# A change to a kernel

A Trainium2 kernel in raw Bass. Each change is traced through the code before it is run; then its result is given, and at the end why.

## The inputs

From the reference program:

~~~python
kernel_name = 'mk_audio_tower_d1_tok_aud1d512_r4_f5ffe8'
~~~

The reference program's inputs, by name, type and shape:

~~~text
x: float32 [64, 4000]
L0_attn_W_in: float32 [644, 128]
L0_attn_conv_w: float32 [384, 1, 4]
L0_attn_conv_b: float32 [384]
L0_attn_dt_bias: float32 [4]
L0_attn_A_log: float32 [4]
L0_attn_D: float32 [4]
L0_attn_norm_w: float32 [256]
L0_attn_W_out: float32 [128, 256]
L0_ffn_gate_w: float32 [128, 16]
L0_ffn_w1: float32 [16, 128, 512]
L0_ffn_b1: float32 [16, 512]
L0_ffn_w2: float32 [16, 512, 128]
L0_ffn_b2: float32 [16, 128]
L0_ffn_sw1: float32 [128, 512]
L0_ffn_sb1: float32 [512]
L0_ffn_sw2: float32 [512, 128]
L0_ffn_sb2: float32 [128]
~~~

## The kernel

This version passes the check below. Parts that the changes do not touch are left out, as marked.

~~~python
from contextlib import ExitStack
import numpy as np
import concourse.bass as bass
from concourse import mybir
F32 = mybir.dt.float32
F16 = mybir.dt.float16
BF16 = mybir.dt.bfloat16
I32 = mybir.dt.int32
U32 = mybir.dt.uint32
ALU = mybir.AluOpType
ACT = mybir.ActivationFunctionType
AX = mybir.AxisListType
B, S = 64, 33
HOP = 128
NBLK = S + 1
TOK = 3 * S
T = -(-B // 3)
PAIRS = T // 2
BANKS = -(-T // 4)
PAIR = 2 * TOK
NTOK = B * S
D, DIN, NST, NH, HD = 128, 256, 64, 4, 64
E, HID, HC = 16, 512, 4
CAP = NTOK // E
EPS = 1e-5
MAIN = 128
LEFT = CAP - MAIN
NL = E * LEFT
SLOTB = 16
SLOTA = -(-CAP // SLOTB)
ROW = D + E
GROUPS = 3
BIG = 4096.0
VALUE0 = T * TOK // 2
# ... lines 35 to 37 left out
BITS = 30
def program(nc, a):
    ctx = ExitStack()
    with ctx:
        def sb(name, shape, dt=F32):
            return ctx.enter_context(nc.sbuf_tensor(name, shape, dt))
        def sem(name):
            return ctx.enter_context(nc.semaphore(name))
        xT = sb("xT", [128, 2, T * TOK])
# ... lines 47 to 61 left out
        gate_w = sb("gate_w", [128, E])
        sw1 = sb("sw1", [128, HID])
        sw2 = sb("sw2", [128, HC, D])
        sb2 = sb("sb2", [TOK, D])
        biases = sb("biases", [128, HC + E * HC + E])
# ... lines 67 to 73 stand in the diff
            at += n
            return consts[:, at - n:at]
        same_e = const(128)
        below = const(128)
        bitf = const(32)
        iota16 = const(16)
        value = const(T)
        diag = const(8)
        earlier = const(NL)
        own_e = const(E)
# ... lines 84 to 90 stand in the diff
        o = sb("o", [TOK, T, D + 1])
        table = sb("table", [TOK, T, ROW])
        stats = sb("stats", [TOK, T, 6])
        small = sb("small", [TOK, 8, T])
        mean, rstd, s_sum, s_dif, s_sq, s_var, shift = (small[:, n, :] for n in range(7))
# ... lines 96 to 103 left out
        work = sb("work", [128, 7300])
        used = [0]
        def carve(p, *shape):
            n = int(np.prod(shape))
            used[0] += n
            assert used[0] <= 7300
            ap = work[0:p, used[0] - n:used[0]]
            names = "abcd"[:len(shape)]
            if len(shape) == 1:
                return ap
            return ap.rearrange(f"p ({' '.join(names)}) -> p {' '.join(names)}", **dict(zip(names[1:], shape[1:])))
# ... lines 115 to 117 left out
        tanhz = carve(128, 2, PAIR)
        xs = carve(128, 2, PAIR)
        bs = carve(NST, PAIR)
        cs = carve(NST, PAIR)
        tanhb = carve(128, PAIR)
        zs = carve(128, 2, PAIR)
        xrow = carve(TOK, 2, DIN)
        lmask = carve(TOK, 2, NH, TOK)
        gm = carve(TOK, 2, NH, TOK)
        yg = carve(128, 2, PAIR)
        ysq = carve(128, 2, PAIR)
        ysum = carve(128, PAIR)
        used[0] = 0
# ... lines 131 to 137 stand in the diff
        ye = uT[:, 0:E * CAP].rearrange("p (e c) -> p e c", e=E)
        mx = sb("mx", [TOK, T])
        den = sb("den", [TOK, T])
        rden = sb("rden", [TOK, T])
        ex = sb("ex", [TOK, T, E])
# ... lines 143 to 153 stand in the diff
        tot = sb("tot", [128, 6])
# ... lines 155 to 175 stand in the diff
        dup = sb("dup", [NL, 4])
        idx_s = sb("idx_s", [NL, 1], U32)
        sc_l = sb("sc_l", [NL, E + 1])
        yel = sb("yel", [128, NL])
        ps = ctx.enter_context(nc.psum_tensor("ps", [128, 8, 512], F32))
        psf = ps[:, :, :].rearrange("p b n -> p (b n)")
        x_ld = {c: sem(f"x_ld{c}") for c, _ in XCUT}
        ld = {n: sem("ld_" + n) for n in (
            "wtok", "w_in", "cols", "rows", "tri", "mask", "ident", "w_out", "gate", "sw1", "sw2",
            "sb2", "biases", "w1", "w2", "consts")}
        h_mm, h_sb, st_a = sem("h_mm"), sem("h_sb"), sem("st_a")
        var_ok, pow_ok, u_ok, uT_mm, uT_sb = sem("var_ok"), sem("pow_ok"), sem("u_ok"), sem("uT_mm"), sem("uT_sb")
        dt_mm, dtx_ok, log_ok, dec_ok, cum_mm, cum_ok = (sem(n) for n in (
            "dt_mm", "dtx_ok", "log_ok", "dec_ok", "cum_mm", "cum_ok"))
        v_step, a_step, p_step = sem("v_step"), sem("a_step"), sem("p_step")
        ua_ok, u2a_ok, shift_ok = sem("ua_ok"), sem("u2a_ok"), sem("shift_ok")
        prep_v, prep_p, exp_a_ok = sem("prep_v"), sem("prep_p"), sem("exp_a_ok")
        x_mm, bc_mm, z_mm, y_mm, seg_mm, xtr_mm, g_mm, o_mm = (sem(n) for n in (
            "x_mm", "bc_mm", "z_mm", "y_mm", "seg_mm", "xtr_mm", "g_mm", "o_mm"))
        raw_ok, taps, tanh_b, tanh_z, tanh_x, exp_ok, xrow_ok, o_sb = (sem(n) for n in (
            "raw_ok", "taps", "tanh_b", "tanh_z", "tanh_x", "exp_ok", "xrow_ok", "o_sb"))
        bc_ok, yd_ok, yg_ok, xs_ok, zs_ok, gm_ok, dec_p, ysq_ok = (sem(n) for n in (
            "bc_ok", "yd_ok", "yg_ok", "xs_ok", "zs_ok", "gm_ok", "dec_p", "ysq_ok"))
        tap_v, tap0_ok, sq_p, ms_ok, rms_ok, skip_ok, dtc_ok, ln_ok = (sem(n) for n in (
            "tap_v", "tap0_ok", "sq_p", "ms_ok", "rms_ok", "skip_ok", "dtc_ok", "ln_ok"))
        h2_ok, st2_ok, u2_ok, u2T_mm, u2T_sb, hb_ok = (sem(n) for n in (
            "h2_ok", "st2_ok", "u2_ok", "u2T_mm", "u2T_sb", "hb_ok"))
        lg_mm, sm_v, sm_a, prob_ok, pT_mm, pT_sb, tab_st = (sem(n) for n in (
            "lg_mm", "sm_v", "sm_a", "prob_ok", "pT_mm", "pT_sb", "tab_st"))
        cmp_ok, cnt_mm, srch_v, l1_mm, hid_ok, l2_mm, stg_ok, out_st = (sem(n) for n in (
            "cmp_ok", "cnt_mm", "srch_v", "l1_mm", "hid_ok", "l2_mm", "stg_ok", "out_st"))
# ... lines 207 to 219 stand in the diff
            return ap[:, bass.ds(t * TOK, n * TOK)]
        def pair(i):
            return not isinstance(i, int) or 0 <= i < PAIRS
        def ps_h(t, n=1):
            return psf[0:TOK, bass.ds(t * 128, n * 128)]
        XA, XB, BC = ps[:, 0, 0:PAIR], ps[:, 0, PAIR:2 * PAIR], ps[:, 1, 0:PAIR]
        Z = ps[:, 2, 0:2 * PAIR]
        SEG = [ps[0:TOK, 3 + j, 0:NH * TOK] for j in range(2)]
        G = [ps[0:TOK, 3 + j, NH * TOK:(NH + 1) * TOK] for j in range(2)]
        Y = ps[:, 5, 0:2 * PAIR].rearrange("p (c n) -> p c n", c=2)
        XR = ps[0:TOK, 6, :].rearrange("p (j c) -> p j c", j=2)
        O = ps[0:TOK, 7, 0:2 * (D + 1)].rearrange("p (j c) -> p j c", j=2)
        @block.sync
        def _(sp):
            for dst, name, key in (
# ... lines 235 to 241 left out
                if isinstance(name, int):
                    sp.dma_start(dst, a["xT"][:, :, name * TOK:key * TOK]).then_inc(x_ld[name], 16)
                    continue
                sp.dma_start(dst, a[name]).then_inc(ld[key], 16)
            sp.wait_ge(prob_ok, 2)
            sp.dma_start(table_dram.rearrange("(t p) c -> p t c", p=TOK), table[:, :, :]).then_inc(tab_st, 16)
            with sp.Fori(0, PAIRS // 2) as i:
                for q in range(2):
                    sp.wait_ge(stg_ok, 2 * i + q + 1)
                    sp.dma_start(out[bass.ds((2 * i + q) * PAIR, PAIR), :].rearrange("(j p) c -> p j c", p=TOK),
                                 stage[:, q, :, :]).then_inc(out_st[q], 16)
# ... lines 253 to 269 stand in the diff
                if pair(i + 1):
                    if pair(i):
                        pe.wait_ge(taps, 3 * i + 3)
                    for dst, c in ((XA, 256), (XB, 384)):
                        mm = pe.matmul(dst, w_in[:, c:c + 128], tile_of(uT, 2 * (i + 1), 2), start=True, stop=True)
                    mm.then_inc(x_mm, 1)
                    pe.matmul(BC, w_in[:, 512:640], tile_of(uT, 2 * (i + 1), 2), start=True, stop=True).then_inc(bc_mm, 1)
                if pair(i):
# ... lines 278 to 280 left out
                    for j in range(2):
# ... lines 282 to 285 left out
                        mm = pe.matmul(SEG[j], ident16[0:TOK, 0:TOK],
                                       mask[:, :].unsqueeze(1).broadcast_to([TOK, NH, TOK]),
                                       start=False, stop=True, skip_group_check=True)
                    mm.then_inc(seg_mm, 1)
                    pe.wait_ge(bc_ok, i + 1)
                    for j in range(2):
                        mm = pe.matmul(G[j], bs[:, j * TOK:(j + 1) * TOK], cs[:, j * TOK:(j + 1) * TOK],
                                       start=True, stop=True)
                    mm.then_inc(g_mm, 1)
                if pair(i - 1):
# ... lines 296 to 299 left out
                    for j in range(2):
                        for hh in range(NH):
                            mm = pe.matmul(Y[64 * (hh % 2):64 * (hh % 2) + 64, hh // 2, j * TOK:(j + 1) * TOK],
                                           xrow[:, j, hh * HD:(hh + 1) * HD], gm[:, j, hh, :], start=True, stop=True)
                    mm.then_inc(y_mm, 1)
                if pair(i):
                    pe.wait_ge(xs_ok, i + 1)
                    for j in range(2):
                        for c in range(2):
                            mm = pe.transpose(XR[:, j, c * 128:(c + 1) * 128], xs[:, c, j * TOK:(j + 1) * TOK],
                                              ident[:, :])
                    mm.then_inc(xtr_mm, 1)
                    if pair(i - 1):
                        pe.wait_ge(zs_ok, i)
                    for c in range(2):
                        mm = pe.matmul(Z[:, c * PAIR:(c + 1) * PAIR], w_in[:, c * 128:(c + 1) * 128],
                                       tile_of(uT, 2 * i, 2), start=True, stop=True)
                    mm.then_inc(z_mm, 1)
                if pair(i - 2):
# ... lines 319 to 322 left out
                    for j in range(2):
# ... lines 324 to 326 left out
                        mm = pe.matmul(O[:, j, D:D + 1], ysum[:, j * TOK:(j + 1) * TOK], share[:, :],
                                       start=True, stop=True)
                    mm.then_inc(o_mm, 1)
            pe.wait_ge(ld["wtok"], 16)
            for t in range(T):
                if t in x_ld:
                    pe.wait_ge(x_ld[t], 16)
                for half in range(2):
                    mm = pe.matmul(ps_h(t), xT[:, half, t * TOK:(t + 1) * TOK], wtok[:, half * D:(half + 1) * D],
                                   start=(half == 0), stop=(half == 1))
                mm.then_inc(h_mm, 1)
            pe.wait_ge(ld["ident"], 16)
# ... lines 339 to 345 left out
            for k, (t0, t1) in enumerate(NORM1):
                pe.wait_ge(h_sb, -(-t1 // 4))
                turn_tiles(t0, t1, u, u_ok, ua_ok, uT_mm)
                if k == 0:
                    pe.wait_ge(ld["w_in"], 16)
                    pe.wait_ge(uT_sb, 2)
                    block_mm(-1)
                for t in range(t0, t1):
                    pe.wait_ge(uT_sb, t // 4 + 1)
                    mm = pe.matmul(ps[0:TOK, 6, t * NH:(t + 1) * NH], tile_of(uT, t), w_in[:, 640:644],
                                   start=True, stop=True)
            mm.then_inc(dt_mm, 1)
            pe.wait_ge(ld["tri"], 16)
            pe.wait_ge(dec_ok, 1)
            pe.matmul(ps[0:TOK, 7, 0:T * NH], tri[:, :], decay, start=True, stop=True).then_inc(cum_mm, 1)
            pe.wait_ge(prep_v, 3)
            for i in range(3):
                block_mm(i)
            with pe.Fori(3, PAIRS - 1) as i:
# ... lines 365 to 377 stand in the diff
            mm.then_inc(lg_mm, 1)
            pe.wait_ge(prob_ok, 2)
            for g in range(GROUPS):
# ... lines 381 to 391 stand in the diff
                                   sw2[:, c, :], start=(c == 0), stop=(c == HC - 1))
# ... lines 393 to 430 stand in the diff
            pe.transpose(ps[:, 7, 0:NL], got[0:NL, E, 0:D], ident[0:NL, 0:NL]).then_inc(xe_mm, 1)
            def first(e):
                pe.wait_ge(got_ld[e], 16)
                if e:
                    pe.wait_ge(xe_sb, e)
                pe.transpose(ps[:, 6 + e % 2, 128 + 0:256], got[:, e, 0:D], ident[:, :]).then_inc(xe_mm, 1)
            def layer1(e):
# ... lines 438 to 441 left out
                for c in range(HC):
                    mm = pe.matmul(ps[:, b + c // 2, (c % 2) * CAP:(c % 2 + 1) * CAP], w1[:, e, c * 128:(c + 1) * 128],
                                   xe[:, e, :], start=True, stop=True)
                mm.then_inc(e1_mm, 1)
            def layer2(e):
# ... lines 447 to 449 left out
                for c in range(HC):
                    mm = pe.matmul(ps[:, 4 + e % 2, 0:CAP], w2[:, e, c * D:(c + 1) * D], hid[:, e % 2, c, 0:CAP],
                                   start=(c == 0), stop=(c == HC - 1))
                mm.then_inc(e2_mm, 1)
            def turn(e):
# ... lines 455 to 457 left out
                pe.transpose(ps[:, 4 + e % 2, 256:384], ye[:, e, 0:MAIN], ident[:, :]).then_inc(yt_mm, 1)
# ... lines 459 to 471 left out
            pe.transpose(ps[0:NL, 6, 0:D], yel[:, :], ident[:, :]).then_inc(yt_mm, 1)
            pe.wait_ge(dup_ok, 1)
            pe.wait_ge(left_ok, 1)
            pe.matmul(ps[0:NL, 6, 256:256 + D], eqm[:, :], yl[:, 0, :], start=True, stop=True).then_inc(left_mm, 1)
        @block.scalar
        def _(act):
            def block_act(i):
                if pair(i + 1):
                    act.wait_ge(x_mm, i + 2)
                    if pair(i):
                        act.wait_ge(xs_ok, i + 1)
                    for c in range(2):
                        tp = act.activation(conv[:, c, :], ps[:, 0, c * PAIR:(c + 1) * PAIR], ACT.Identity,
                                            scale=conv_w[:, 4 * c + 3:4 * c + 4], bias=conv_b[:, c:c + 1])
                    tp.then_inc(tap0_ok, 1)
                    act.wait_ge(bc_mm, i + 2)
                    act.activation(conv[:, 2, :], BC, ACT.Identity, scale=conv_w[:, 11:12], bias=conv_b[:, 2:3])\
                       .then_inc(tap0_ok, 1)
                if pair(i):
                    if isinstance(i, int) and i == 0:
                        act.wait_ge(cum_ok, 1)
                    act.wait_ge(g_mm, i + 1)
                    for j in range(2):
                        for hh in range(NH):
                            ex_ = act.activation(lmask[:, j, hh, :], SEG[j][:, hh * TOK:(hh + 1) * TOK], ACT.Exp,
                                                 bias=bias_s[:, bass.ds((2 * i + j) * NH + hh, 1)])
                    ex_.then_inc(exp_ok, 1)
                    act.wait_ge(xtr_mm, i + 1)
                    if pair(i - 1):
                        act.wait_ge(y_mm, i)
                    act.activation(xrow[:, :, :], XR, ACT.Copy).then_inc(xrow_ok, 1)
                    act.wait_ge(z_mm, i + 1)
                    act.activation(tanhz[:, :, :].rearrange("p c n -> p (c n)"), Z, ACT.Tanh, scale=0.5).then_inc(tanh_z, 1)
                if pair(i + 1):
                    act.wait_ge(taps, 3 * i + 6)
                    act.activation(tanhb[:, :], conv[:, 2, :], ACT.Tanh, scale=0.5).then_inc(tanh_b, 1)
                    act.activation(tanh3[:, 0:2, :], conv[:, 0:2, :], ACT.Tanh, scale=0.5).then_inc(tanh_x, 1)
                if pair(i - 2):
                    act.wait_ge(o_mm, i - 1)
                    act.activation(o[:, bass.ds(2 * (i - 2), 2), :], O, ACT.Copy).then_inc(o_sb, 1)
# ... lines 512 to 522 left out
            def keep_turned(g, turned, kept):
                n = min(4, T - 4 * g)
                act.wait_ge(turned, 4 * g + n)
                act.activation(tile_of(uT, 4 * g, n).rearrange("p (t c) -> p t c", t=n),
                               psf[:, g * 512:g * 512 + n * 128].rearrange("p (t c) -> p t c", t=n)[:, :, 0:TOK],
                               ACT.Copy).then_inc(kept, 1)
# ... lines 529 to 544 left out
            act.wait_ge(ld["cols"], 16)
            block_act(-1)
            act.wait_ge(ld["rows"], 16)
# ... lines 548 to 556 left out
            act.activation(tanhz[:, 0, 0:1], ident[:, 0:1], ACT.Tanh).then_inc(a_step, 1)
            act.wait_ge(a_step, 4)
            for i in range(3):
                block_act(i)
            with act.Fori(3, PAIRS - 1) as i:
# ... lines 562 to 572 stand in the diff
                keep_turned(g, u2T_mm, u2T_sb)
            act.wait_ge(sm_v, 1)
            act.activation(ex[:, :, :], prob[:, 0:T, :], ACT.Exp).then_inc(sm_a, 1)
            act.wait_ge(ld["biases"], 16)
            def gelu(p, q):
                act.wait_ge(l1_mm, p + 1)
                for c in range(HC):
                    g_ = act.activation(hid[:, q, c, :], ps[:, 2 * q + c // 2, (c % 2) * PAIR:(c % 2 + 1) * PAIR],
                                        ACT.Gelu_apprx_tanh, bias=sb1[:, c:c + 1])
                g_.then_inc(hid_ok, 1)
# ... lines 583 to 590 left out
            act.wait_ge(l2_mm, PAIRS)
            for e in range(E):
# ... lines 593 to 596 left out
                for c in range(HC):
                    g_ = act.activation(hid[:, e % 2, c, 0:CAP], ps[:, b + c // 2, (c % 2) * CAP:(c % 2 + 1) * CAP],
                                        ACT.Gelu_apprx_tanh, bias=b1[:, e * HC + c:e * HC + c + 1])
                g_.then_inc(e1_ok, 1)
        @block.gpsimd
        def _(pool):
            pool.memset(half_neg[:, :], -0.5).then_inc(p_step, 1)
            pool.memset(ones[:, :], 1.0).then_inc(prep_p, 1)
# ... lines 605 to 611 stand in the diff
                pool.tensor_tensor(rstd[:, t0:t1], s_var[:, t0:t1], half_neg[:, t0:t1], ALU.pow).then_inc(pow_ok, 1)
            pool.wait_ge(ld["ident"], 16)
            pool.tensor_copy(ident16[:, :], ident[:, :]).then_inc(prep_v, 1)
            root(1, *NORM1[0])
            pool.wait_ge(ld["mask"], 16)
# ... lines 617 to 619 left out
            pool.wait_ge(ld["cols"], 16)
            pool.wait_ge(ld["w_out"], 16)
            for c in range(2):
                wo = pool.tensor_scalar(w_out[:, c, :], w_out_raw[:, c, :], norm_w[:, c:c + 1], None, ALU.mult)
            wo.then_inc(prep_v, 1)
            pool.wait_ge(ld["rows"], 16)
            pool.tensor_tensor(d_eye[:, :, :], ident[0:TOK, 0:TOK].unsqueeze(1).broadcast_to([TOK, NH, TOK]),
                               d_row.unsqueeze(2).broadcast_to([TOK, NH, TOK]), ALU.mult).then_inc(p_step, 1)
# ... lines 628 to 633 left out
            def block_pool(i):
                if pair(i + 1) and pair(i):
                    pool.wait_ge(seg_mm, i + 1)
                    pair_decay(i + 1)
                if pair(i):
                    pool.wait_ge(gm_ok, i + 1)
                    for j in range(2):
                        sk = pool.tensor_tensor(gm[:, j, :, :], gm[:, j, :, :], d_eye[:, :, :], ALU.add)
                    sk.then_inc(skip_ok, 1)
                if pair(i - 2):
                    if isinstance(i, int) and i == 2:
                        pool.wait_ge(prep_p, 3)
                    pool.wait_ge(o_sb, i - 1)
                    ms, rs = (rms[:, k, bass.ds(2 * (i - 2), 2)] for k in range(2))
                    pool.tensor_tensor(ms, o[:, bass.ds(2 * (i - 2), 2), D], eps16[:, :], ALU.add)\
                        .then_inc(ms_ok, 1)
                    pool.wait_ge(ms_ok, i - 1)
                    pool.tensor_tensor(rs, ms, half_neg[:, 0:2], ALU.pow).then_inc(rms_ok, 1)
                if pair(i - 1):
                    pool.wait_ge(yg_ok, i)
                    pool.tensor_tensor(ysq[:, :, :], yg[:, :, :], yg[:, :, :], ALU.mult).then_inc(sq_p, 1)
                    pool.wait_ge(sq_p, i)
                    pool.tensor_tensor(ysum[:, :], ysq[:, 0, :], ysq[:, 1, :], ALU.add).then_inc(ysq_ok, 1)
            for i in range(3):
                block_pool(i)
# ... lines 659 to 678 stand in the diff
            pool.wait_ge(out_st[0], 16 * (PAIRS // 2 + 2))
            pool.wait_ge(out_st[1], 16 * (PAIRS // 2))
            for e in range(E):
                pool.wait_ge(ys_ok, e + 1)
                if e:
                    pool.wait_ge(added, 16 * e)
                pool.indirect_dma_start(out, bass.IndirectOffsetOnAxis(idx[:, e:e + 1], 0), ys[:, e % 4, :], None,
                                        compute_op=ALU.add).then_inc(added, 16)
            pool.wait_ge(left_ok, 2)
            pool.wait_ge(added, 16 * E)
            pool.indirect_dma_start(out, bass.IndirectOffsetOnAxis(idx_s[:, 0:1], 0), yl[:, 1, :], None,
                                    compute_op=ALU.add).then_inc(added, 16)
            pool.wait_ge(added, 16 * (E + 1))
        @block.vector
        def _(dve):
            done = [0]
            def chain(ins):
                done[0] += 1
                ins.then_inc(v_step, 1)
                dve.wait_ge(v_step, done[0])
            def block_dve(i):
                if pair(i + 1):
                    for n in range(1, 4):
                        for c in range(3):
# ... lines 703 to 708 left out
                            dve.scalar_tensor_tensor(dst[:, :, n:S], src[:, :, 0:S - n],
                                                     conv_w[:, 4 * c + 3 - n:4 * c + 4 - n], dst[:, :, n:S],
                                                     ALU.mult, ALU.add).then_inc(tap_v if n < 3 else taps, 1)
# ... lines 712 to 729 left out
                if pair(i - 1):
# ... lines 731 to 734 left out
                    dve.tensor_tensor(yg[:, :, :], Y, zs[:, :, :], ALU.mult).then_inc(yg_ok, 1)
                if pair(i - 3):
                    dve.wait_ge(rms_ok, i - 2)
                    for j in range(2):
                        dve.scalar_tensor_tensor(h[:, 2 * (i - 3) + j, :], o[:, 2 * (i - 3) + j, 0:D],
                                                 rms[:, 1, bass.ds(2 * (i - 3) + j, 1)], h[:, 2 * (i - 3) + j, :],
                                                 ALU.mult, ALU.add).then_inc(h2_ok, 1)
# ... lines 742 to 751 left out
            def variance(t0, t1):
# ... lines 753 to 760 left out
                dve.tensor_tensor(v_, q_, d_, ALU.add).then_inc(var_ok, 1)
            def normalise(k, t0, t1, src, dst, ok):
# ... lines 763 to 765 left out
                for t in range(t0, t1, 2):
                    dve.tensor_scalar(dst[:, t, 0:D], src[:, t, :], mean[:, t:t + 1], rstd[:, t:t + 1],
                                      ALU.subtract, ALU.mult).then_inc(ok, 1)
# ... lines 769 to 777 left out
            dve.wait_ge(ld["consts"], 16)
            dve.tensor_copy(bit_i[:, :], bitf)
            dve.wait_ge(ld["cols"], 16)
            block_dve(-1)
            dve.wait_ge(dt_mm, 1)
            dve.wait_ge(ld["rows"], 16)
            per_tile = lambda ap: ap.unsqueeze(1).broadcast_to([TOK, T, NH])
            tiles = lambda ap: ap.rearrange("p (t h) -> p t h", h=NH)
            dve.tensor_tensor(tiles(dt_x), tiles(ps[0:TOK, 6, 0:T * NH]), per_tile(dt_bias), ALU.add).then_inc(dtx_ok, 1)
# ... lines 787 to 792 left out
            dve.tensor_scalar(dt_c, dt, 1e-19, 0.25, ALU.max, ALU.mult).then_inc(dtc_ok, 1)
# ... lines 794 to 798 left out
            with dve.Fori(3, PAIRS - 1) as i:
                block_dve(i)
            block_dve(PAIRS - 1)
            dve.wait_ge(st2_ok, NORM2[0][1])
            variance(*NORM2[0])
            block_dve(PAIRS)
            normalise(4, *NORM2[0], h, table, u2_ok)
            block_dve(PAIRS + 1)
            block_dve(PAIRS + 2)
            dve.wait_ge(st2_ok, T)
# ... lines 809 to 815 stand in the diff
            dve.tensor_tensor(prob[:, 0:T, :], lg, over_e(mx[:, :]), ALU.subtract).then_inc(sm_v, 1)
            dve.wait_ge(sm_a, 1)
            chain(dve.tensor_reduce(den[:, :], ex[:, :, :], AX.X, ALU.add))
            chain(dve.reciprocal(rden[:, :], den[:, :]))
            dve.tensor_tensor(table[:, :, D:ROW], ex[:, :, :], over_e(rden[:, :]), ALU.mult).then_inc(prob_ok, 1)
            dve.wait_ge(sm_v, 1)
            chain(dve.tensor_tensor(prob[:, 0:T, :], ex[:, :, :], over_e(rden[:, :]), ALU.mult))
            dve.tensor_scalar(prob[:, T - 1, :], prob[:, T - 1, :], valid[0:TOK, :], invalid[0:TOK, :],
                              ALU.mult, ALU.add).then_inc(prob_ok, 1)
# ... lines 825 to 865 stand in the diff
            for k in range(2):
                for g in range(GROUPS):
                    sc_ = dve.tensor_tensor_scan(rank[:, k, g, :], ones[:, :], m6[:, k, g, :], 0.0, ALU.mult, ALU.add)
            chain(sc_)
# ... lines 870 to 877 stand in the diff
                for g in range(GROUPS):
                    st_ = dve.scalar_tensor_tensor(rank[:, k, g, :], rank[:, k, g, :], off[:, 3 * k + g:3 * k + g + 1],
                                                   m6[:, k, g, :], ALU.add, ALU.mult)
            dve.tensor_scalar(ge[:, :, :], ge[:, :, :], -BIG, BIG - 1, ALU.mult, ALU.add)
            chain(st_)
# ... lines 883 to 923 stand in the diff
                dve.wait_ge(xe_mm, e + 2)
                dve.tensor_copy(xe[:, e, 0:MAIN], ps[:, 6 + e % 2, 128:256]).then_inc(xe_sb, 1)
            def bias2(e):
                dve.wait_ge(e2_mm, e + 1)
                dve.tensor_scalar(ye[:, e, :], ps[:, 4 + e % 2, 0:CAP], b2[:, e:e + 1], None, ALU.add).then_inc(ye_ok, 1)
            def scale(e):
# ... lines 930 to 932 left out
                dve.tensor_scalar(ys[:, e % 4, :], ps[:, 4 + e % 2, 256:384], got[:, e, D + e:D + e + 1], None,
                                  ALU.mult).then_inc(ys_ok, 1)
# ... lines 935 to 944 left out
            dve.tensor_copy(yel[:, :].rearrange("p (e r) -> p e r", e=E), ye[:, :, MAIN:CAP]).then_inc(yel_ok, 1)
# ... lines 946 to 950 left out
            dve.tensor_scalar(yl[:, 0, :], ps[0:NL, 6, 0:D], sc_l[:, E:E + 1], None, ALU.mult).then_inc(left_ok, 1)
            dve.wait_ge(left_mm, 1)
            dve.tensor_copy(yl[:, 1, :], ps[0:NL, 6, 256:256 + D]).then_inc(left_ok, 1)
    return nc
def constants():
    n = np.arange(2 * HOP, dtype=np.float64) + 0.5
    mdct = np.sqrt(4.0 / HOP) * np.cos(np.outer(n + HOP / 2, np.pi / HOP * n[:HOP]))
    wtok = np.sin(np.pi * n / (2 * HOP))[:, None].astype(np.float32) * mdct.astype(np.float32)
    r = np.arange(TOK)
    seq = r[:, None] // S == r[None, :] // S
    tri = (seq & (r[:, None] <= r[None, :])).astype(np.float32)
    q = np.arange(128)
    same = (q[:, None] % E == q[None, :] % E)
    below = same & (q[:, None] // E < q[None, :] // E)
    ea, el = q // SLOTA, q // LEFT
    parts = [
        same, below,
        np.tile([2.0 ** (BITS - 1 - k) if k < BITS else 0.0 for k in range(32)], (128, 1)),
        np.tile(np.arange(16.0), (128, 1)),
        q[:, None] + TOK * np.arange(T)[None, :] - float(VALUE0),
# ... lines 971 to 977 stand in the diff
        "mask": np.where(tri > 0, 0.0, -1e30).astype(np.float32),
        "ident": np.eye(128, dtype=np.float32),
        "consts": np.concatenate([np.asarray(p, np.float32) for p in parts], axis=1),
    }
def layout(i):
    x = np.zeros((3 * T, NBLK * HOP), np.float32)
# ... lines 984 to 986 left out
    cols = np.concatenate([
        i["L0_attn_norm_w"].reshape(2, 128).T, conv_w, i["L0_attn_conv_b"].reshape(3, 128).T], axis=1)
    return {
# ... lines 990 to 992 left out
        "rows": np.tile(np.concatenate([i["L0_attn_dt_bias"], i["L0_attn_A_log"], i["L0_attn_D"]]), (TOK, 1)),
# ... lines 994 to 997 left out
        "sb2": np.tile(i["L0_ffn_sb2"], (TOK, 1)),
# ... lines 999 to 1014 left out
~~~

## The check

Each version is built for the chip and then run in the instruction-level simulator with its race detector on. The run must end, and the outputs must be finite and agree with the reference within bounds. A version can fail by a data race, a semaphore race, a deadlock, NaN or inf, wrong values, a read of memory that it has not written, or a refusal by the build. The simulator fills memory that was never written with NaN and refuses most reads of bytes that still belong to an earlier tile.

## Change 1, to the kernel above

~~~diff
--- before.py
+++ after.py
@@ -67,7 +67,7 @@
         sb1, b1, b2 = biases[:, 0:HC], biases[:, HC:HC + E * HC], biases[:, HC + E * HC:]
         w1 = sb("w1", [128, E, HID])
         w2 = sb("w2", [128, E, HC * D])
-        consts = sb("consts", [128, 256 + 32 + 16 + T + 8 + NL + E + 4])
+        consts = sb("consts", [128, 256 + 32 + 16 + T + 8 + NL + E + 4 + SLOTB + MAIN])
         at = 0
         def const(n):
             nonlocal at
@@ -84,7 +84,8 @@
         valid = const(1)
         invalid = const(1)
         dummy = const(1)
-        big = const(1)
+        last_a = const(1)
+        slide = const(SLOTB + MAIN)
         h = sb("h", [TOK, T, D])
         u = sb("u", [TOK, T, D])
         uT = sb("uT", [128, T * TOK])
@@ -131,7 +132,6 @@
         got = carve(128, E + 1, ROW)
         ys = carve(128, 4, D)
         yl = carve(NL, 2, D)
-        dg = carve(8 * SLOTA, 2, 8, SLOTB)
         hid = carve(128, 2, HC, PAIR)
         stage = carve(TOK, 2, 2, D)
         xe = xT[:, 0, 0:E * CAP].rearrange("p (e c) -> p e c", e=E)
@@ -143,11 +143,12 @@
         prob = sb("prob", [TOK, 8 * GROUPS, E])
         pse = sb("pse", [128, GROUPS, TOK])
         hits = sb("hits", [128, GROUPS, TOK])
-        cnt = sb("cnt", [128, 1])
+        cnt = sb("cnt", [128, 1], F16)
         bit_i = sb("bit_i", [128, 32], I32)
-        cur = sb("cur", [128, 1], I32)
         cand = sb("cand", [128, 1], I32)
-        step_i = sb("step_i", [128, 1], I32)
+        kept = sb("kept", [128, 1], I32)
+        drop = sb("drop", [128, 1], I32)
+        same16 = sb("same16", [128, 128], F16)
         m6 = sb("m6", [128, 2, GROUPS, TOK])
         ge = sb("ge", [128, GROUPS, TOK])
         rank = sb("rank", [128, 2, GROUPS, TOK])
@@ -155,21 +156,24 @@
         pre = sb("pre", [128, 6])
         off = sb("off", [128, 6])
         pos = sb("pos", [128, GROUPS, TOK])
-        pos_i = sb("pos_i", [TOK, T * E], I32)
-        pa_i = sb("pa_i", [TOK, T * E], I32)
-        pb_i = sb("pb_i", [TOK, T * E], I32)
-        pa_f = sb("pa_f", [TOK, T * E])
-        pb_f = sb("pb_f", [TOK, T * E])
+        pos_i = sb("pos_i", [TOK, E, T], I32)
+        pa_i = sb("pa_i", [TOK, E, T], I32)
+        pb_i = sb("pb_i", [TOK, E, T], I32)
+        pa_h = sb("pa_h", [TOK, E, T], F16)
+        pb_h = sb("pb_h", [TOK, E, T], F16)
+        iota_t = sb("iota_t", [TOK, SLOTB, T], F16)
+        value16 = sb("value16", [TOK, T], F16)
+        slide16 = sb("slide16", [128, SLOTB + MAIN], F16)
+        sel16 = sb("sel16", [128, NL], F16)
         hotV = o[:, :, :].rearrange("p t c -> p (t c)")[:, 0:T * E * SLOTA // 2].bitcast(F16)\
-            .rearrange("p (t e n) -> p t e n", e=E, n=SLOTA)
-        hotA = xT[0:TOK, 1, 0:T * E * SLOTA // 2].bitcast(F16).rearrange("p (t e n) -> p t e n", e=E, n=SLOTA)
-        hotB = u[:, :, :].rearrange("p t c -> p (t c)").bitcast(F16).rearrange("p (t e n) -> p t e n", e=E, n=SLOTB)
-        dsum = sb("dsum", [8 * SLOTA, 2, SLOTB])
-        lst = sb("lst", [8 * SLOTA, 2, SLOTB], U32)
+            .rearrange("p (e n t) -> p e n t", e=E, n=SLOTA)
+        hotA = xT[0:TOK, 1, 0:T * E * SLOTA // 2].bitcast(F16).rearrange("p (e n t) -> p e n t", e=E, n=SLOTA)
+        hotB = u[:, :, :].rearrange("p t c -> p (t c)").bitcast(F16).rearrange("p (e n t) -> p e n t", e=E, n=SLOTB)
+        dg = sb("dg", [8 * SLOTA, 2, 8, SLOTB], F16)
+        dgl = sb("dgl", [8 * SLOTA, NL], F16)
         idx = sb("idx", [128, E], U32)
         idx_l = sb("idx_l", [NL, 1], U32)
         idx_lf = sb("idx_lf", [NL, 1])
-        idx_row = sb("idx_row", [NL, NL], U32)
         idx_rowf = sb("idx_rowf", [NL, NL])
         eqm = sb("eqm", [NL, NL])
         eqe = sb("eqe", [NL, NL])
@@ -207,13 +211,12 @@
         out_st = [sem("out_st0"), sem("out_st1")]
         tot_ok, off_mm, pos_ok, posT_mm, hot_ok, lst_mm, lst_ok, lst_st = (sem(n) for n in (
             "tot_ok", "off_mm", "pos_ok", "posT_mm", "hot_ok", "lst_mm", "lst_ok", "lst_st"))
-        idx_ld = [sem(f"idx_ld{n}") for n in range(3)]
+        dg_ok, idx_mm, idx_ok = sem("dg_ok"), sem("idx_mm"), sem("idx_ok")
         got_ld = [sem(f"got_ld{n}") for n in range(E + 1)]
         xe_mm, xe_sb, e1_mm, e1_ok, e2_mm, ye_ok, yt_mm, ys_ok, added = (sem(n) for n in (
             "xe_mm", "xe_sb", "e1_mm", "e1_ok", "e2_mm", "ye_ok", "yt_mm", "ys_ok", "added"))
         yel_ok, left_ok, left_mm, dup_ok = sem("yel_ok"), sem("left_ok"), sem("left_mm"), sem("dup_ok")
         table_dram = nc.dram_tensor("table_dram", (T * TOK, ROW), F32).ap()
-        list_dram = nc.dram_tensor("list_dram", (E, SLOTA * SLOTB), U32).ap()
         out = a["out"]
         block = ctx.enter_context(nc.Block())
         def tile_of(ap, t, n=1):
@@ -253,17 +256,6 @@
             sp.wait_ge(stg_ok, PAIRS)
             sp.dma_start(out[(PAIRS - 1) * PAIR:NTOK - S, :], stage[:, 0, 0, :]).then_inc(out_st[0], 16)
             sp.dma_start(out[NTOK - S:NTOK, :], stage[0:S, 0, 1, :]).then_inc(out_st[0], 16)
-            sp.wait_ge(lst_ok, 1)
-            for half in range(2):
-                sp.dma_start(list_dram[8 * half:8 * half + 8, :].rearrange("e (a b) -> (e a) b", b=SLOTB),
-                             lst[:, half, :]).then_inc(lst_st, 16)
-            sp.wait_ge(lst_st, 32)
-            sp.dma_start(idx[:, :], list_dram[:, 0:MAIN].rearrange("e p -> p e"),
-                         allow_slow_non_contiguous=True).then_inc(idx_ld[0], 16)
-            sp.dma_start(idx_l[:, :], list_dram[:, MAIN:CAP].rearrange("e (r o) -> e r o", o=1)).then_inc(idx_ld[1], 16)
-            sp.dma_start(idx_row[:, :].rearrange("p (e r) -> p e r", e=E),
-                         list_dram[:, MAIN:CAP].rearrange("(o e) r -> o e r", o=1).broadcast_to([NL, E, LEFT])
-                         ).then_inc(idx_ld[2], 16)
         @block.tensor
         def _(pe):
             def block_mm(i):
@@ -365,13 +357,12 @@
                 block_mm(i)
             block_mm(PAIRS - 1)
             block_mm(PAIRS)
+            block_mm(PAIRS + 1)
             pe.wait_ge(ld["gate"], 16)
             pe.wait_ge(zs_ok, PAIRS)
             pe.wait_ge(yg_ok, PAIRS)
             for k, (t0, t1) in enumerate(NORM2):
                 turn_tiles(t0, t1, table, u2_ok, u2a_ok, u2T_mm)
-                if k == 0:
-                    block_mm(PAIRS + 1)
                 for t in range(t0 // 4 * 4, t1 if t1 == T else t1 // 4 * 4):
                     pe.wait_ge(u2T_sb, t // 4 + 1)
                     mm = pe.matmul(ps[0:TOK, 6, t * E:(t + 1) * E], tile_of(uT, t), gate_w[:, :], start=True, stop=True)
@@ -381,11 +372,11 @@
                 mm = pe.transpose(ps[:, 7, g * TOK:(g + 1) * TOK],
                                   prob[:, 8 * g:8 * g + 8, :].rearrange("p t e -> p (t e)"), ident[0:TOK, 0:TOK])
             mm.then_inc(pT_mm, 1)
-            def l1(p, q):
-                for c in range(HC):
+            def l1(p, q, c0, c1):
+                for c in range(c0, c1):
                     mm = pe.matmul(ps[:, 2 * q + c // 2, (c % 2) * PAIR:(c % 2 + 1) * PAIR],
                                    sw1[:, c * 128:(c + 1) * 128], tile_of(uT, 2 * p, 2), start=True, stop=True)
-                mm.then_inc(l1_mm, 1)
+                return mm
             def l2(q, j):
                 for c in range(HC):
                     mm = pe.matmul(ps[0:TOK, 4 + q, j * D:(j + 1) * D], hid[:, q, c, j * TOK:(j + 1) * TOK],
@@ -393,38 +384,61 @@
                 return mm
             def count(n):
                 pe.wait_ge(cmp_ok, n + 1)
-                pe.matmul(ps[:, 7, 0:1], same_e, cnt[:, :], start=True, stop=True).then_inc(cnt_mm, 1)
+                pe.matmul(ps[:, 7, 0:1], same16[:, :], cnt[:, :], start=True, stop=True).then_inc(cnt_mm, 1)
             pe.wait_ge(ld["sw1"], 16)
             pe.wait_ge(ld["sw2"], 16)
-            pe.wait_ge(ld["consts"], 16)
+            pe.wait_ge(prep_p, 9)
             pe.wait_ge(pT_sb, 1)
-            with pe.Fori(0, PAIRS // 2) as i:
+            def part(i, q):
+                p = 2 * i + q
+                count(3 * p)
+                l1(p, q, 0, 3)
+                count(3 * p + 1)
+                l1(p, q, 3, HC).then_inc(l1_mm, 1)
+                if not isinstance(p, int) or p > 0:
+                    pe.wait_ge(hid_ok, p)
+                    if not isinstance(p, int) or p > 2:
+                        pe.wait_ge(stg_ok, p - 2)
+                    l2(1 - q, 0)
+                count(3 * p + 2)
+                if not isinstance(p, int) or p > 0:
+                    l2(1 - q, 1).then_inc(l2_mm, 1)
+            for i in range(2):
                 for q in range(2):
-                    count(6 * i + 3 * q)
-                    l1(2 * i + q, q)
-                    count(6 * i + 3 * q + 1)
-                    pe.wait_ge(hid_ok, 2 * i + q + 1)
-                    l2(q, 0)
-                    count(6 * i + 3 * q + 2)
-                    l2(q, 1).then_inc(l2_mm, 1)
-            l1(PAIRS - 1, 0)
-            pe.wait_ge(hid_ok, PAIRS)
-            pe.wait_ge(stg_ok, PAIRS - 1)
-            l2(0, 0)
-            l2(0, 1).then_inc(l2_mm, 1)
+                    part(i, q)
+            with pe.Fori(2, PAIRS // 2) as i:
+                part(i, 0)
+                part(i, 1)
+            l1(PAIRS - 1, 0, 0, HC).then_inc(l1_mm, 1)
+            pe.wait_ge(stg_ok, PAIRS - 3)
+            l2(1, 0)
+            l2(1, 1).then_inc(l2_mm, 1)
             pe.wait_ge(tot_ok, 1)
             pe.matmul(ps[:, 7, 0:6], same_e, pre[:, :], start=True, stop=False)
             pe.matmul(ps[:, 7, 0:6], below, tot[:, :], start=False, stop=True).then_inc(off_mm, 1)
+            pe.wait_ge(hid_ok, PAIRS)
+            pe.wait_ge(stg_ok, PAIRS - 2)
+            l2(0, 0)
+            l2(0, 1).then_inc(l2_mm, 1)
             pe.wait_ge(pos_ok, 1)
             for g in range(GROUPS):
                 mm = pe.transpose(ps[0:TOK, 6, g * 128:(g + 1) * 128], pos[:, g, :], ident[:, :])
             mm.then_inc(posT_mm, 1)
-            pe.wait_ge(hot_ok, 1)
-            for t in range(T):
-                for half in range(2):
-                    mm = pe.matmul(ps[0:8 * SLOTA, 2 + half, 0:8 * SLOTB], hotV[:, t, 8 * half:8 * half + 8, :],
-                                   hotB[:, t, 8 * half:8 * half + 8, :], start=(t == 0), stop=(t == T - 1))
-            mm.then_inc(lst_mm, 1)
+            for half in range(2):
+                pe.wait_ge(hot_ok, half + 1)
+                for t in range(T):
+                    mm = pe.matmul(ps[0:8 * SLOTA, 2 + half, 0:8 * SLOTB],
+                                   hotV[:, 8 * half:8 * half + 8, :, t].rearrange("p e n -> p (e n)"),
+                                   hotB[:, 8 * half:8 * half + 8, :, t].rearrange("p e n -> p (e n)"),
+                                   start=(t == 0), stop=(t == T - 1))
+                mm.then_inc(lst_mm, 1)
+            pe.wait_ge(dg_ok, 1)
+            pe.matmul(ps[0:NL, 5, 32:32 + NL], sel16[0:8 * SLOTA, :], dgl[:, :], start=True, stop=True)
+            pe.matmul(ps[0:NL, 5, 16:17], dgl[:, :], sel16[0:8 * SLOTA, 0:1], start=True, stop=True).then_inc(idx_mm, 1)
+            for b in range(SLOTB):
+                mm = pe.matmul(ps[:, 4, 0:E], slide16[0:8 * SLOTA, SLOTB - b:SLOTB - b + MAIN],
+                               dg[:, :, :, b].rearrange("p k e -> p (k e)"), start=(b == 0), stop=(b == SLOTB - 1))
+            mm.then_inc(idx_mm, 1)
             pe.wait_ge(ld["w1"], 16)
             pe.wait_ge(ld["w2"], 16)
             pe.wait_ge(got_ld[E], 16)
@@ -562,11 +576,11 @@
                 block_act(i)
             block_act(PAIRS - 1)
             block_act(PAIRS)
+            block_act(PAIRS + 1)
             act.wait_ge(shift_ok, 4)
             normalise(*NORM2[0], h, table, u2a_ok)
             for g in range(NORM2[0][1] // 4):
                 keep_turned(g, u2T_mm, u2T_sb)
-            block_act(PAIRS + 1)
             act.wait_ge(shift_ok, 5)
             normalise(*NORM2[1], h, table, u2a_ok)
             for g in range(NORM2[0][1] // 4, BANKS):
@@ -605,7 +619,6 @@
             pool.memset(share[:, :], 1.0 / DIN).then_inc(prep_p, 1)
             pool.memset(eps16[:, :], 16 * EPS).then_inc(prep_p, 1)
             pool.memset(prob[:, :, :], -1.0).then_inc(prep_p, 1)
-            pool.memset(cur[:, :], 0).then_inc(prep_p, 1)
             pool.wait_ge(p_step, 1)
             def root(k, t0, t1):
                 pool.wait_ge(var_ok, k)
@@ -659,20 +672,26 @@
             with pool.Fori(3, PAIRS - 1) as i:
                 block_pool(i)
             block_pool(PAIRS - 1)
+            block_pool(PAIRS)
             root(4, *NORM2[0])
-            block_pool(PAIRS)
             block_pool(PAIRS + 1)
             root(5, *NORM2[1])
+            pool.wait_ge(ld["consts"], 16)
+            pool.tensor_copy(same16[:, :], same_e).then_inc(prep_p, 1)
+            pool.tensor_copy(value16[:, :], value[0:TOK, :]).then_inc(prep_p, 1)
+            pool.tensor_copy(iota_t[:, :, :], iota16[0:TOK, :].unsqueeze(2).broadcast_to([TOK, SLOTB, T])).then_inc(prep_p, 1)
+            pool.tensor_copy(slide16[:, :], slide).then_inc(prep_p, 1)
+            pool.tensor_copy(sel16[:, :], last_a.broadcast_to([128, NL])).then_inc(prep_p, 1)
             pool.wait_ge(u2_ok, T // 2)
             pool.wait_ge(u2a_ok, T // 2)
             pool.wait_ge(ld["sb2"], 16)
             pool.tensor_tensor(h[:, :, :], h[:, :, :], sb2[:, :].unsqueeze(1).broadcast_to([TOK, T, D]), ALU.add)\
                 .then_inc(hb_ok, 1)
             pool.wait_ge(tab_st, 16)
-            pool.wait_ge(idx_ld[1], 16)
+            pool.wait_ge(idx_ok, 1)
             pool.indirect_dma_start(got[0:NL, E, :], None, table_dram, bass.IndirectOffsetOnAxis(idx_l[:, 0:1], 0))\
                 .then_inc(got_ld[E], 16)
-            pool.wait_ge(idx_ld[0], 16)
+            pool.wait_ge(idx_ok, 2)
             for e in range(E):
                 pool.indirect_dma_start(got[:, e, :], None, table_dram, bass.IndirectOffsetOnAxis(idx[:, e:e + 1], 0))\
                     .then_inc(got_ld[e], 16)
@@ -809,7 +828,7 @@
             variance(*NORM2[1])
             normalise(5, *NORM2[1], h, table, u2_ok)
             dve.wait_ge(lg_mm, 1)
-            dve.wait_ge(prep_p, 5)
+            dve.wait_ge(prep_p, 4)
             lg = ps[0:TOK, 6, 0:T * E].rearrange("p (t e) -> p t e", e=E)
             over_e = lambda ap: ap.unsqueeze(2).broadcast_to([TOK, T, E])
             chain(dve.tensor_reduce(mx[:, :], lg, AX.X, ALU.max))
@@ -825,41 +844,38 @@
             dve.wait_ge(pT_sb, 1)
             chain(dve.tensor_copy(cand[:, :], bit_i[:, 0:1]))
             thr = cand[:, :].bitcast(F32)
-            dve.wait_ge(hb_ok, 1)
-            def step(n, i3):
+            def step(n):
                 dve.tensor_scalar(hits[:, :, :], pse[:, :, :], thr[:, 0:1], 0.0, ALU.is_ge, ALU.add,
                                   accum_out=cnt[:, :]).then_inc(cmp_ok, 1)
+                dve.tensor_tensor(kept[:, :], cand[:, :], bit_i[:, bass.ds(n + 1, 1)], ALU.bitwise_xor).then_inc(srch_v, 1)
                 dve.wait_ge(cnt_mm, n + 1)
-                dve.tensor_scalar(step_i[:, :], ps[:, 7, 0:1], CAP - 0.5, bitf[:, bass.ds(n, 1)], ALU.is_ge, ALU.mult)\
+                dve.tensor_scalar(drop[:, :], ps[:, 7, 0:1], CAP - 0.5, bitf[:, bass.ds(n, 1)], ALU.is_lt, ALU.mult)\
                     .then_inc(srch_v, 1)
-                dve.wait_ge(srch_v, 3 * n + 1)
-                dve.tensor_tensor(cur[:, :], cur[:, :], step_i[:, :], ALU.bitwise_or).then_inc(srch_v, 1)
                 dve.wait_ge(srch_v, 3 * n + 2)
-                dve.tensor_tensor(cand[:, :], cur[:, :], bit_i[:, bass.ds(n + 1, 1)], ALU.bitwise_or).then_inc(srch_v, 1)
+                dve.tensor_tensor(cand[:, :], kept[:, :], drop[:, :], ALU.bitwise_xor).then_inc(srch_v, 1)
                 dve.wait_ge(srch_v, 3 * n + 3)
-            def add_rows(p, q):
+            def add_rows(i, q):
+                p = 2 * i + q
                 dve.wait_ge(l2_mm, p + 1)
+                if not isinstance(i, int) or i > 0:
+                    dve.wait_ge(out_st[q], 16 * i)
                 dve.tensor_tensor(stage[:, q, :, :].rearrange("p j c -> p (j c)"), ps[0:TOK, 4 + q, 0:2 * D],
                                   h[:, bass.ds(2 * p, 2), :].rearrange("p j c -> p (j c)"), ALU.add).then_inc(stg_ok, 1)
             def part(i, q):
-                step(6 * i + 3 * q, None)
-                first = isinstance(i, int) and i < 1
-                if not (first and q == 0):
-                    if not first and (q or not isinstance(i, int)):
-                        dve.wait_ge(out_st[1 - q], 16 * i if q else 16 * i - 16)
-                    add_rows(2 * i + q - 1, 1 - q)
-                step(6 * i + 3 * q + 1, None)
-                step(6 * i + 3 * q + 2, None)
+                step(6 * i + 3 * q)
+                if not isinstance(i, int) or i > 0:
+                    add_rows(i - 1, q)
+                step(6 * i + 3 * q + 1)
+                step(6 * i + 3 * q + 2)
             part(0, 0)
             part(0, 1)
+            dve.wait_ge(hb_ok, 1)
             part(1, 0)
             part(1, 1)
             with dve.Fori(2, PAIRS // 2) as i:
                 part(i, 0)
                 part(i, 1)
-            dve.wait_ge(out_st[1], 16 * (PAIRS // 2 - 1))
-            add_rows(PAIRS - 2, 1)
-            tau = cur[:, :].bitcast(F32)
+            tau = thr
             dve.tensor_scalar(ge[:, :, :], pse[:, :, :], tau[:, 0:1], None, ALU.is_ge)
             chain(dve.tensor_scalar(m6[:, 1, :, :], pse[:, :, :], tau[:, 0:1], None, ALU.is_equal))
             chain(dve.tensor_tensor(m6[:, 0, :, :], ge[:, :, :], m6[:, 1, :, :], ALU.subtract))
@@ -870,8 +886,7 @@
             chain(dve.tensor_copy(tot[:, :], rank[:, :, :, TOK - 1].rearrange("p k g -> p (k g)")))
             chain(dve.tensor_tensor_scan(pre[:, :], ones[:, 0:6], tot[:, :], 0.0, ALU.mult, ALU.add))
             dve.tensor_tensor(pre[:, :], pre[:, :], tot[:, :], ALU.subtract).then_inc(tot_ok, 1)
-            dve.wait_ge(out_st[0], 16 * (PAIRS // 2))
-            add_rows(PAIRS - 1, 0)
+            add_rows(PAIRS // 2 - 1, 0)
             dve.wait_ge(off_mm, 1)
             chain(dve.tensor_copy(off[:, :], ps[:, 7, 0:6]))
             for k in range(2):
@@ -883,41 +898,44 @@
             chain(dve.tensor_tensor(pos[:, :, :], rank[:, 0, :, :], rank[:, 1, :, :], ALU.add))
             dve.tensor_tensor(pos[:, :, :], pos[:, :, :], ge[:, :, :], ALU.add).then_inc(pos_ok, 1)
             dve.wait_ge(posT_mm, 1)
-            chain(dve.tensor_copy(pos_i[:, :], ps[0:TOK, 6, 0:T * E]))
-            dve.tensor_scalar(pa_i[:, :], pos_i[:, :], 4, None, ALU.logical_shift_right)
-            chain(dve.tensor_scalar(pb_i[:, :], pos_i[:, :], SLOTB - 1, None, ALU.bitwise_and))
-            dve.tensor_copy(pa_f[:, :], pa_i[:, :])
-            chain(dve.tensor_copy(pb_f[:, :], pb_i[:, :]))
-            hot = lambda ap, n: ap.rearrange("p (t e) -> p t e", e=E).rearrange("p t e -> p (t e)").unsqueeze(2)\
-                .broadcast_to([TOK, T * E, n])
-            flat = lambda ap: ap.rearrange("p t e n -> p (t e) n")
-            chain(dve.tensor_tensor(flat(hotA[:, :, :, :]), hot(pa_f[:, :], SLOTA),
-                                    iota16[0:TOK, 0:SLOTA].unsqueeze(1).broadcast_to([TOK, T * E, SLOTA]), ALU.is_equal))
-            dve.tensor_tensor(hotV[:, :, :, :].rearrange("p t e n -> p t (e n)"),
-                              hotA[:, :, :, :].rearrange("p t e n -> p t (e n)"),
-                              value[0:TOK, :].unsqueeze(2).broadcast_to([TOK, T, E * SLOTA]), ALU.mult)
-            dve.tensor_tensor(flat(hotB[:, :, :, :]), hot(pb_f[:, :], SLOTB),
-                              iota16[0:TOK, :].unsqueeze(1).broadcast_to([TOK, T * E, SLOTB]), ALU.is_equal)\
-                .then_inc(hot_ok, 1)
-            dve.wait_ge(lst_mm, 1)
-            chain(dve.tensor_tensor(dg[:, :, :, :],
-                                    ps[0:8 * SLOTA, 2:4, 0:8 * SLOTB].rearrange("p k (e b) -> p k e b", e=8),
-                                    diag[0:8 * SLOTA, :].unsqueeze(1).unsqueeze(3).broadcast_to([8 * SLOTA, 2, 8, SLOTB]),
-                                    ALU.mult))
-            for k in range(2):
-                dr = dve.tensor_reduce(dsum[:, k, :], dg[:, k, :, :].rearrange("p e b -> p b e"), AX.X, ALU.add)
-            chain(dr)
-            dve.tensor_scalar(lst[:, :, :], dsum[:, :, :], float(VALUE0), None, ALU.add).then_inc(lst_ok, 1)
-            dve.wait_ge(idx_ld[1], 16)
-            dve.wait_ge(idx_ld[2], 16)
-            dve.tensor_copy(idx_lf[:, :], idx_l[:, :])
-            chain(dve.tensor_copy(idx_rowf[:, :], idx_row[:, :]))
+            by_e = lambda ap: ap.rearrange("p (t e) -> p e t", e=E)
+            chain(dve.tensor_copy(pos_i[:, :, :], by_e(ps[0:TOK, 6, 0:T * E])))
+            dve.tensor_scalar(pa_i[:, :, :], pos_i[:, :, :], 4, None, ALU.logical_shift_right)
+            chain(dve.tensor_scalar(pb_i[:, :, :], pos_i[:, :, :], SLOTB - 1, None, ALU.bitwise_and))
+            dve.tensor_copy(pa_h[:, :, :], pa_i[:, :, :])
+            chain(dve.tensor_copy(pb_h[:, :, :], pb_i[:, :, :]))
+            dve.wait_ge(prep_p, 9)
+            for half in range(2):
+                es = slice(8 * half, 8 * half + 8)
+                hot = lambda ap, n: ap[:, es, :].unsqueeze(2).broadcast_to([TOK, 8, n, T])
+                number = lambda n: iota_t[:, 0:n, :].unsqueeze(1).broadcast_to([TOK, 8, n, T])
+                chain(dve.tensor_tensor(hotA[:, es, :, :], hot(pa_h, SLOTA), number(SLOTA), ALU.is_equal))
+                dve.tensor_tensor(hotV[:, es, :, :].rearrange("p e n t -> p (e n) t"),
+                                  hotA[:, es, :, :].rearrange("p e n t -> p (e n) t"),
+                                  value16[:, :].unsqueeze(1).broadcast_to([TOK, 8 * SLOTA, T]), ALU.mult)
+                dve.tensor_tensor(hotB[:, es, :, :], hot(pb_h, SLOTB), number(SLOTB), ALU.is_equal).then_inc(hot_ok, 1)
+                if half == 0:
+                    add_rows(PAIRS // 2 - 1, 1)
+            for half in range(2):
+                dve.wait_ge(lst_mm, half + 1)
+                chain(dve.tensor_tensor(dg[:, half, :, :],
+                                        ps[0:8 * SLOTA, 2 + half, 0:8 * SLOTB].rearrange("p (e b) -> p e b", e=8),
+                                        diag[0:8 * SLOTA, :].unsqueeze(2).broadcast_to([8 * SLOTA, 8, SLOTB]),
+                                        ALU.mult))
+            dve.tensor_copy(dgl[:, :].rearrange("p (k e r) -> p k e r", k=2, e=8), dg[:, :, :, 0:LEFT]).then_inc(dg_ok, 1)
+            dve.wait_ge(idx_mm, 1)
+            dve.tensor_scalar(idx_l[:, :], ps[0:NL, 5, 16:17], float(VALUE0), None, ALU.add).then_inc(idx_ok, 1)
+            dve.wait_ge(idx_mm, 2)
+            dve.tensor_scalar(idx[:, :], ps[:, 4, 0:E], float(VALUE0), None, ALU.add).then_inc(idx_ok, 1)
+            dve.tensor_scalar(idx_lf[:, :], ps[0:NL, 5, 16:17], float(VALUE0), None, ALU.add)
+            chain(dve.tensor_scalar(idx_rowf[:, :], ps[0:NL, 5, 32:32 + NL], float(VALUE0), None, ALU.add))
             chain(dve.tensor_scalar(eqm[:, :], idx_rowf[:, :], idx_lf[:, 0:1], None, ALU.is_equal))
             chain(dve.tensor_tensor(eqe[:, :], eqm[:, :], earlier[0:NL, :], ALU.mult))
             chain(dve.tensor_reduce(dup[:, 0:1], eqe[:, :], AX.X, ALU.max))
             chain(dve.tensor_scalar(dup[:, 1:2], dummy[0:NL, :], idx_lf[:, 0:1], None, ALU.subtract))
             dve.scalar_tensor_tensor(idx_s[:, :], dup[:, 1:2], dup[:, 0:1], idx_lf[:, :], ALU.mult, ALU.add)\
                 .then_inc(dup_ok, 1)
+            add_rows(PAIRS // 2, 0)
             dve.wait_ge(xe_mm, 1)
             dve.tensor_copy(xe[:, :, MAIN:CAP], ps[:, 7, 0:NL].rearrange("p (e r) -> p e r", e=E)).then_inc(xe_sb, 1)
             def take(e):
@@ -971,7 +989,9 @@
         ea[:, None] == np.arange(8)[None, :],
         np.arange(NL)[None, :] < q[:, None],
         el[:, None] == np.arange(E)[None, :],
-        (q < S)[:, None], (q < S)[:, None] - 1.0, (NTOK + q)[:, None], np.full((128, 1), BIG)]
+        (q < S)[:, None], (q < S)[:, None] - 1.0, (NTOK + q)[:, None],
+        ((q % SLOTA == SLOTA - 1) & (q < 8 * SLOTA))[:, None],
+        np.arange(SLOTB + MAIN)[None, :] == SLOTB + SLOTB * (q % SLOTA)[:, None]]
     return {
         "wtok": wtok.reshape(2, HOP, HOP).transpose(1, 0, 2).reshape(128, 2 * D),
         "tri": tri,
~~~

### Trace

1. Hunks in order, with T=22, PAIRS=11, TOK=99, PAIR=198, E=16, CAP=132, NL=64, SLOTA=9, SLOTB=16.
 - `consts` grows by 144 columns; `big` becomes `last_a`, and `slide` is new.
 - `dg` leaves the carve. `cnt` becomes F16; `kept`, `drop`, `same16` are new; `cur`, `step_i` go.
 - The position buffers go to (e, t) order, with F16 `pa_h` and `pb_h` for `pa_f` and `pb_f`, and the one-hot buffers to (e, n, t) order; `dgl`, `sel16`, `iota_t`, `value16`, `slide16` are new; `lst`, `dsum`, `idx_row` go.
 - `dg_ok`, `idx_mm`, `idx_ok` replace `idx_ld`; `list_dram` and its SP DMAs go.
 - `block_mm/act/pool` tails move.
 - PE `l1`/`l2` loop: `l1` is split, `l2` lags by one pair, and the tail is rewritten (banks 0-5, 7).
 - List matmuls run per half (banks 2, 3), with index matmuls into banks 4 and 5.
 - Pool: one `prep_p` increment is removed and five are added.
 - DVE: xor search, `add_rows` moved, one-hots per half, indices read from PSUM.
 - `constants()` follows.

2. `prep_p`. Printed increments are ones, share, eps16 and prob, making 4, and then the five copies, making 9. `dve.wait_ge(prep_p, 4)` covers the prob memset, and `block_pool`'s wait for 3 still covers eps16. PE waits for 9 before `same16`; the copies follow `root(5, ...)`, which needs only `variance(*NORM2[1])`, issued earlier on DVE. No cycle appears.

3. Search. Does the xor form give the same threshold? Start: cand = bit 0. Step n sets `kept = cand ^ bit[n+1]`, and `drop` is bit n when the count is below 131.5; `cand = kept ^ drop` clears bit n. At n=29, bit 30 is 0 and cand is final, so `tau = thr` holds. `srch_v` runs 3n+1 (kept), 3n+2 (drop), 3n+3 (cand), and the waits match. Each partition's count is at most 297, exact in F16, and the matmul sums in fp32. Whether the builder objects to an F16 `accum_out` is not stated by the Trainium skill.

4. Tail reorder. `block_pool(11)` now precedes `root(4)`. The printed waits of `block_pool(11)` are `o_sb` 10 and `yg_ok` 11. DVE reaches `block_dve(11)` after `variance(*NORM2[0])` and before `normalise(4, ...)`, so `root(4)` is not needed sooner. `block_act(12)` before `normalise` waits on `o_mm` 11, from `block_mm(12)`, which also moved ahead of `turn_tiles`. That closes.

5. `l1`/`l2` loop, p=0: `count(0)`, `l1` chunks 0-2, `count(1)`, chunk 3, `l1_mm` 1, `count(2)`. p=1: after `l1_mm` 2, `pe.wait_ge(hid_ok, 1)`, then `l2(0, 0)` for pair 0. p=3: `hid_ok` 3, `stg_ok` 1, then `l2` for pair 2 into bank 4, whose previous user was pair 0. p=9: `hid_ok` 9, `stg_ok` 7, `l2` for pair 8. Bank reuse by `l1(p)` needs gelu(p-2), which is `hid_ok` p-1, already waited in part p-1. `hid` half q is rewritten by gelu(p) only after `l1_mm` p+1, issued behind `l2` of pair p-2. The steady state closes.

6. Loop tail:
 `l1(PAIRS - 1, 0, 0, HC).then_inc(l1_mm, 1)`
 `pe.wait_ge(stg_ok, PAIRS - 3)`
 `l2(1, 0)`.
 This is pair 9, reading `hid[:, 1]`, written by gelu(9), whose completion is `hid_ok` 10. What makes PE wait for it? The last `hid_ok` wait is p=9's, value 9. After it come `count(29)`, waiting `cmp_ok` 30 from DVE, and `stg_ok` 8. The latter is `add_rows` of pair 7, which depends on `l2_mm` 8 and so at most on gelu(7). The DVE search chain does not include gelu(9). `pe.wait_ge(hid_ok, PAIRS)` stands only after `l2(1, 1)` and the offset matmuls.

7. The other direction: gelu(9) starts after `l1_mm` 10 and signals only through `hid_ok`. So ScalarE's writes of `hid[:, 1, c, :]` and PE's reads of the same bytes are unordered. The old loop waited `hid_ok` 2i+q+1 before `l2` of that same pair. The overview states that engines are independent and synchronise only through semaphores, so elapsed search time orders nothing.

8. `add_rows` counts. `part(i, q)` stages pair 2(i-1)+q, waiting `out_st[q]` at 16(i-1); i=2 gives 16, the first transfer of that slot. The tail stages pairs 8, 9 and 10 by `add_rows(4,0)`, `add_rows(4,1)`, `add_rows(5,0)`; the last waits `out_st[0]` 80. `l2_mm` ends at 9+1+1=11, matching `act.wait_ge(l2_mm, PAIRS)`. `hb_ok` precedes `part(1, 0)`, the first reader of `h`.

9. One-hots and indices. Values run -1089 to 1088, exact in F16. The slide column for j is 16-b+j, equal to 16+16a at j=16a+b; a=8 falls outside 128, and `last_a` picks it for the leftovers. Bank 5 columns 16 and 32:96 are written after `dg_ok`, which follows `add_rows(4, 1)`, so pair 9 has been read.

10. Bank 4. `ps[:, 4, 0:E]` is written after `dg_ok`. Pair 10's `l2(0, ...)` left its result in bank 4, columns 0:256, and its reader `add_rows(PAIRS // 2, 0)` stands after `dve.wait_ge(idx_mm, 2)`. Thus columns 0:16 are replaced by list indices before they are added into `stage`. These accesses are ordered, so this is no race; it spoils the last pair's rows in the output.

11. Weighing. Two faults stand. The missing order between gelu(9) and `l2(1, 0)` is on every schedule without a semaphore edge, and the detector meets it during the run, earlier than the bank 4 clobber, which only the final comparison would show. A builder refusal over the F16 accumulator remains a smaller possibility. The forecast is a data race on `hid[:, 1]`, with wrong values behind it.

Verdict before the run: it fails with a data race (chance of passing: 4 in 100).

### Result

The version failed with a data race.

~~~text
RaceCondition: Single-core race (core 0)
READ(work) without proper synchronization with prior op WRITE(work) which is Activation instruction #263, but this READ is only synchronized with Activation instructions through #262.
Prior Instruction I-1470 : ACT Activation wait:S[l1_mm]>=R[Activation_tmp_1467] out=[dt.float32@work_set+4008:[[7300, 128], [1, 198]]] in=[dt.float32@ps_set+1024:[[4096, 128], [1, 198]], dt.float32@biases_set:[[84, 128], [1, 1]], 1, 0] func=ActivationFunctionType.Gelu_apprx_tanh 
Current Instruction I-779 :  PE Matmult wait:S[stg_ok]>=8 out=[dt.float32@ps_set+2560:[[4096, 99], [1, 128]]] in=[dt.float32@sw2_set:[[512, 128], [1, 128]], dt.float32@work_set+4008:[[7300, 128], [1, 99]]] start_tensor_calc=True stop_tensor_calc=False tile_size=(128, 128) tile_position=(0, 0) 
~~~

## Trying a fix

Step 6 found this fault: PE `Matmult` I-779, waiting `stg_ok` 8, reads `work_set+4008` in `l2(1, 0)`, while Activation #263 writes it and synchronization reaches only #262. `hid_ok` 10 must come first. Step 10's bank 4 clobber is a second fault, mended by moving the list indices to free columns.

~~~diff
--- before.py
+++ after.py
@@ -411,4 +411,5 @@
                 part(i, 1)
             l1(PAIRS - 1, 0, 0, HC).then_inc(l1_mm, 1)
+            pe.wait_ge(hid_ok, PAIRS - 1)
             pe.wait_ge(stg_ok, PAIRS - 3)
             l2(1, 0)
@@ -437,5 +438,5 @@
             pe.matmul(ps[0:NL, 5, 16:17], dgl[:, :], sel16[0:8 * SLOTA, 0:1], start=True, stop=True).then_inc(idx_mm, 1)
             for b in range(SLOTB):
-                mm = pe.matmul(ps[:, 4, 0:E], slide16[0:8 * SLOTA, SLOTB - b:SLOTB - b + MAIN],
+                mm = pe.matmul(ps[:, 4, 256:256 + E], slide16[0:8 * SLOTA, SLOTB - b:SLOTB - b + MAIN],
                                dg[:, :, :, b].rearrange("p k e -> p (k e)"), start=(b == 0), stop=(b == SLOTB - 1))
             mm.then_inc(idx_mm, 1)
@@ -927,5 +928,5 @@
             dve.tensor_scalar(idx_l[:, :], ps[0:NL, 5, 16:17], float(VALUE0), None, ALU.add).then_inc(idx_ok, 1)
             dve.wait_ge(idx_mm, 2)
-            dve.tensor_scalar(idx[:, :], ps[:, 4, 0:E], float(VALUE0), None, ALU.add).then_inc(idx_ok, 1)
+            dve.tensor_scalar(idx[:, :], ps[:, 4, 256:256 + E], float(VALUE0), None, ALU.add).then_inc(idx_ok, 1)
             dve.tensor_scalar(idx_lf[:, :], ps[0:NL, 5, 16:17], float(VALUE0), None, ALU.add)
             chain(dve.tensor_scalar(idx_rowf[:, :], ps[0:NL, 5, 32:32 + NL], float(VALUE0), None, ALU.add))
~~~

gelu(9) raises `hid_ok` to 10 and needs only `l1_mm` 10, issued earlier, so the new wait orders the read and closes no cycle. Columns 256:272 of bank 4 lie beyond pair 10's 0:256; `start=True` clears written-bits there but no data, and DVE reads the indices before the expert transposes reuse those columns. The remaining risk is a hidden fault in the expert waits left out or in the new F16 list path. Chance of passing: 85 in 100.

The patched version passed the check.

The run confirms the patched version as a whole under the simulator's check, not on a chip. The wait cures the race: `l2(1, 0)` reads what gelu(9) writes, so it has to come after it. The index columns were not tested alone; adding pair 10's rows before `dg_ok` would also mend that. That gelu(9) needs only `l1_mm` 10 rests on the left-out ScalarE lines around `gelu`. That the indices are read before the expert transposes follows from printed waits, `got_ld[e]` in `first(e)` behind Pool's wait for `idx_ok` 2, as long as the left-out calls place each `turn(e)` after its `first(e)`.

## Why change 1 failed

By the Trainium skill's architecture page, engines synchronise only through semaphores, and unsynced access to the same memory is a real hazard, so a chip could read old `hid` bytes; not run there. Before the change each pair's own `hid_ok` count, `2 * i + q + 1`, stood ahead of its `l2(q, 0)`. For bank 4 the rule is that a PSUM region may be rewritten only after its last reader.

The trace in hindsight. The forecast was right. Step 6 decided it, with step 7 naming the bytes. Step 4's list of the printed waits of `block_pool(11)` leaves out `ms_ok` 10 and `sq_p` 11, which Pool raises itself, so its ordering stands. Step 8 calls `part(1, 0)` the first reader of `h`; `normalise` reads `h` earlier, and `part(1, 0)` is only the first to read it with `sb2` added, which is what `hb_ok` guards. Steps 4, 5 and 6 lean on left-out lines for some PE waits and the ScalarE loop around `gelu`; the message settles gelu(9) against `l2(1, 0)`.

Step 10's second fault is real in the printed code: the `slide16` index matmuls overwrite bank 4 columns 0:16 before `add_rows(PAIRS // 2, 0)` reads 0:256. The patched version does not have it, since it moves them to `256:256 + E`, columns 256 to 271. Its wrong values were not run alone. The patched version keeps the F16 `cnt` accumulator, so step 3's doubt about a refusal is settled for this build.

To carry over. When a software-pipelined loop is made to lag by one trip, check that the tail's drained trip still waits for its own producer's count, and that a PSUM region reused after the loop has had its last, now later, reader.
